# A change to a kernel

A Trainium2 kernel in raw Bass. Each change is traced through the code before it is run; then its result is given, and at the end why.

## The inputs

The reference program's inputs, by name, type and shape:

~~~text
x: float32 [2, 1024, 256]
ctx_1024: float32 [2, 154, 256]
fside_Bx16xSxS2_0: float32 [2, 16, 1024, 154]
mask_Bx16xSxS2_bk1: bool [2, 16, 1024, 154]
L0_attn_W_to: float32 [128, 256]
L0_attn_log_decay: float32 [64]
L0_attn_frequencies: float32 [64]
L0_attn_W_from: float32 [256, 128]
L0_attn_ln1_g: float32 [256]
L0_attn_ln1_b: float32 [256]
L0_attn_ln3_g: float32 [256]
L0_attn_ln3_b: float32 [256]
L0_attn_W_ffn1: float32 [1024, 256]
L0_attn_b_ffn1: float32 [1024]
L0_attn_W_ffn2: float32 [256, 1024]
L0_attn_b_ffn2: float32 [256]
L0_xattn_Wq: float32 [256, 256]
L0_xattn_bq: float32 [256]
L0_xattn_Wk: float32 [256, 256]
L0_xattn_bk: float32 [256]
L0_xattn_Wv: float32 [256, 256]
L0_xattn_bv: float32 [256]
L0_xattn_Wo: float32 [256, 256]
L0_xattn_bo: float32 [256]
L0_ffn_w1: float32 [1024, 256]
L0_ffn_conv_w: float32 [1024, 1, 3]
L0_ffn_conv_b: float32 [1024]
L0_ffn_w2: float32 [256, 1024]
L1_attn_Q: float32 [64, 256, 16]
L1_attn_K: float32 [64, 256, 16]
L1_attn_V: float32 [64, 256, 16]
L1_attn_W: float32 [256, 64, 16]
L1_xattn_q_weights: float32 [256, 16, 64]
L1_xattn_k_weights: float32 [256, 16, 64]
L1_xattn_v_weights: float32 [256, 16, 64]
L1_xattn_g_weights: float32 [256, 16, 64]
L1_xattn_g_bias: float32 [16, 64]
L1_xattn_o_weights: float32 [16, 64, 256]
L1_xattn_o_bias: float32 [256]
L1_ffn_w_gate: float32 [768, 256]
L1_ffn_w_up: float32 [768, 256]
L1_ffn_w_down: float32 [256, 768]
~~~

## The kernel

This version passes the check below. Parts that the changes do not touch are left out, as marked.

~~~python
from contextlib import ExitStack
import numpy as np
import concourse.bass as bass
from concourse import mybir
F32 = mybir.dt.float32
F32R = mybir.dt.float32r
BF16 = mybir.dt.bfloat16
U8 = mybir.dt.uint8
I16 = mybir.dt.int16
U16 = mybir.dt.uint16
ALU = mybir.AluOpType
ACT = mybir.ActivationFunctionType
AX = mybir.AxisListType
P = 128
B, S, D = 2, 1024, 256
# ... lines 16 to 43 left out
    def wait_ge(self, name, value):
        if value > self.met.get(name, 0):
            self.met[name] = value
            self.eng.wait_ge(self.sem(name), value)
# ... lines 48 to 155 left out
        bank, name, value = turn_room(k, L, T)
# ... lines 157 to 204 left out
        bank, half = turn_room(k, L, T)[0], net_half(L, T)
# ... lines 206 to 220 left out
        kind, srcs, dst, bank, by = k.flips[n]
# ... lines 222 to 259 left out
    kind, srcs, dst, bank, by = k.flips[n]
    bank = k.room.get(("flip", n), (bank,))[0]
    return k.PS[:, bank, :] if srcs[0].dtype == F32 else k.PS[:, bank, :].bitcast(BF16), srcs[0].shape[0], srcs[0].shape[1]
def flip_source(k, n):
    kind, srcs, dst, bank, by = k.flips[n]
# ... lines 265 to 545 left out
class Chain:
# ... lines 547 to 551 left out
    def offer(self, passed):
        close = 1 if passed >= 100 else 0
        while self.step and all(s in self.o.number for s in self.needs.get(self.step, ())):
            self.left -= passed
            passed = 0
# ... lines 557 to 570 left out
        for kind, wait in (*(beside if aside(L, t) else alone), ("put", 0)):
# ... lines 572 to 764 left out
        for kind, wait in (("sum", g["sum3"]), ("mean", 0), ("square", 0), ("root", 0), ("shift", g["shift3"]), ("side", 0)):
            yield wait, (kind, 3, T)
    else:
        for kind, wait in (("r", g["r3"]), ("stats", 0), ("aggr", 0), ("unit", 0)):
            yield wait, (kind, 3, T)
def near_tensor(e, w, k):
    sem, at, PS = k.sem, k.order.at, k.PS
# ... lines 772 to 862 left out
    sem, at, PS = k.sem, k.order.at, k.PS
# ... lines 864 to 901 left out
    sem, at, PS = k.sem, k.order.at, k.PS
# ... lines 903 to 1034 left out
    sem, at, PS = k.sem, k.order.at, k.PS
# ... lines 1036 to 1102 left out
    sem, at, PS = k.sem, k.order.at, k.PS
# ... lines 1104 to 1153 left out
    sem, at, a, PS = k.sem, k.order.at, k.a, k.PS
# ... lines 1155 to 1214 left out
    for n, (kind, srcs, dst, bank, by) in enumerate(k.flips):
# ... lines 1216 to 1229 left out
def causal_order(k):
# ... lines 1231 to 1237 left out
    rounds = causal_rounds()
    beside = [[] for _ in rounds]
# ... lines 1240 to 1254 left out
    for n in range(len(rounds)):
# ... lines 1256 to 1267 left out
    n = len(rounds) - 1
# ... lines 1269 to 1272 left out
    for step in o.steps:
# ... lines 1274 to 1289 left out
        for key, name, value in ends:
            if key in k.room:
                continue
# ... lines 1293 to 1296 left out
def tail_order(k):
# ... lines 1298 to 1320 left out
    rounds = len(chains) + 2
    for n in range(rounds):
        o.add(*[step for i, chain in enumerate(chains) if 0 <= n - i < 3 for step in chain[n - i]])
        for _ in range(len(extra) * (n + 1) // rounds - len(extra) * n // rounds):
            o.add(*extra[_ + len(extra) * n // rounds])
# ... lines 1326 to 1338 left out
class Rounds:
    def __init__(self):
        self.tiles = causal_rounds()
        self.before = [sum(len(x) for x in self.tiles[:n]) for n in range(len(self.tiles) + 1)]
    def places(self, n):
        start = 0
        for t, (u, qt) in enumerate(self.tiles[n]):
# ... lines 1346 to 1349 left out
    def passed(self, n, t, h):
        return 2 * self.before[n] + h * len(self.tiles[n]) + t + 1
    def slot(self, n, t=0):
        return n % 2 * 2 + t
def causal_column(n, t):
    tiles = causal_rounds()[n]
    return 1 - t if len(tiles) == 2 and tiles[0][0] == tiles[1][0] else t
# ... lines 1357 to 1359 left out
def causal_tensor(e, w, k):
    sem, at, PS, rounds = k.sem, k.order.at, k.PS, Rounds()
    def cq(u, blk):
        b, pair = u // HP, u % HP
        bank, name, value = k.room["cq", u, blk]
# ... lines 1365 to 1370 left out
        y.then_inc(sem("c.qmm"), 1)
    def ck(u, blk):
        b, pair = u // HP, u % HP
        bank, name, value = k.room["ck", u, blk]
        w.wait_ge(name, value)
        if u == 0:
            w.wait_ge("flip.scalar", k.first["ck"])
            w.wait_ge("ln.put", at("put", 4, 3 + 4 * blk))
        for c in range(DC):
            y = e.matmul(PS[:, bank, :], k.wqkv[1][:, c, pair * P:(pair + 1) * P], k.XT[:, c, b * S + blk * 512:b * S + (blk + 1) * 512], start=c == 0, stop=c == DC - 1)
        y.then_inc(sem("c.kmm"), 1)
    def cv(u, hf):
        b, pair = u // HP, u % HP
        bank, name, value = k.room["cv", u, hf]
        w.wait_ge(name, value)
        if u == 0:
            w.wait_ge("flip.scalar", k.first["cv"])
            w.wait_ge("ln.put", at("put", 4, 3 + 4 * hf))
        for q in range(4):
            t0 = b * S + (hf * 4 + q) * P
            for c in range(DC):
                y = e.matmul(PS[:, bank, q * P:(q + 1) * P], k.XT[:, c, t0:t0 + P], k.wqkv[2][:, c, pair * P:(pair + 1) * P], start=c == 0, stop=c == DC - 1)
        y.then_inc(sem("c.vmm"), 1)
    def cs(n):
        for t, u, qt, start in rounds.places(n):
            w.wait_ge("c.q", at("cq", u, qt // 4))
            w.wait_ge("c.k", at("ck", u, qt // 4))
            c0, c1 = start * P, (start + qt + 1) * P
            for lo in [c0] + ([512] if c0 < 512 < c1 else []):
                hi = min(c1, (lo // 512 + 1) * 512)
                for h in range(2):
                    if n:
                        w.wait_ge("c.exp", rounds.passed(n - 1, (len(rounds.tiles[n - 1]) - 1) * (lo // 512), h))
                    rows_ = slice(h * 64, (h + 1) * 64)
                    y = e.matmul(PS[:, 2 * h + lo // 512, lo % 512:lo % 512 + hi - lo], k.qT[u % 2][rows_, qt * P:(qt + 1) * P], k.kT[u % 2][rows_, lo - c0:hi - c0],
                                 start=True, stop=True, skip_group_check=True)
                    if hi == c1:
                        y.then_inc(sem("c.score"), 1)
    def ct(n):
        starts = [start for *_, start in rounds.places(n)]
        for i, group in enumerate(causal_groups(n)):
            bank, name, value = k.room["ct", n, i]
            w.wait_ge(name, value)
            for q, (h, t, j) in enumerate(group):
                w.wait_ge(("c.normal0", "c.normal1")[h], rounds.before[n] + t + 1)
                y = e.transpose(PS[:, bank, q * P:(q + 1) * P], k.px[n % 2][:, h, (starts[t] + j) * P:(starts[t] + j + 1) * P], k.ident[:, :])
            y.then_inc(sem("c.turn"), 1)
    def cp(n):
        for i in range(len(causal_groups(n))):
            by, m, _ = k.piece["ct", n, i]
            w.wait_ge("c.pT." + by, m)
        w.wait_ge("c.y", n)
        for t, u, qt, start in rounds.places(n):
            w.wait_ge("c.v", at("cv", u, qt // 4))
            c = causal_column(n, t) * P
            for j in range(qt + 1):
                for h in range(2):
                    y = e.matmul(PS[h * 64:(h + 1) * 64, 6, c:c + P], k.V[u % 2][:, j, h * 64:(h + 1) * 64], k.pT[n % 2][:, (1 - h) * BT + start + j, :],
                                 start=j == 0, stop=j == qt, skip_group_check=True)
        y.then_inc(sem("c.pv"), 1)
    def zout(T):
        t, bank = T % BT, T % 2
        w.wait_ge("c.y", ROUNDS * HP // 2 * (T // BT + 1))
        for by in ("scalar", "vector"):
            w.wait_ge("flip." + by, k.turned[by])
        if T < BT:
            bank, name, value = k.room["zout", T]
            w.wait_ge(name, value)
        elif t >= 2:
            w.wait_ge("ln.put", at("put", 5, T - 2))
        for p in range(HP):
            y = e.matmul(PS[:, bank, 0:D], k.YT[:, p, t * P:(t + 1) * P], k.WzT[:, p, :], start=p == 0, stop=p == HP - 1)
        y.then_inc(sem("c.zout"), 1)
    return {"cq": cq, "ck": ck, "cv": cv, "cs": cs, "ct": ct, "cp": cp, "zout": zout}
def causal_scalar(e, w, k):
    sem, at, PS, rounds = k.sem, k.order.at, k.PS, Rounds()
    def cq(u, blk):
        w.wait_ge("c.qmm", at("cq", u, blk))
        w.wait_ge("t2.conv", len(k.conv_pe))
        e.mul(k.qT[u % 2][:, blk * 512:(blk + 1) * 512], PS[:, k.room["cq", u, blk][0], :], -1.0 / 256).then_inc(sem("c.q"), 1)
# ... lines 1451 to 1463 stand in the diff
    def ct(n):
        for i in range(2):
            turned(n, i)
    def ctl(n):
        turned(n, 3)
    def turned(n, i):
        group, (_, _, m) = causal_groups(n)[i], k.piece["ct", n, i]
        w.wait_ge("c.turn", m)
        e.copy(k.pT[n % 2][:, 4 * i:4 * i + len(group), :].rearrange("p b q -> p (b q)"), PS[:, k.room["ct", n, i][0], 0:len(group) * P]).then_inc(sem("c.pT.scalar"), 1)
    def cy(n):
        tiles = rounds.tiles[n]
        (u, qt), (v, low) = tiles[0], tiles[-1]
        w.wait_ge("c.pv", n + 1)
        if len(tiles) == 1:
            e.copy(k.YT[:, u % HP, qt * P:(qt + 1) * P], PS[:, 6, 0:P]).then_inc(sem("c.y"), 1)
            return
        if u == v:
            dst = k.YT[:, u % HP, :].rearrange("p (t q) -> p t q", q=P)[:, low:qt + 1:qt - low, :]
        else:
            dst = k.YT[:, u % HP:v % HP + 1, qt * P:(qt + 1) * P]
        e.copy(dst, PS[:, 6, 0:2 * P].rearrange("p (t q) -> p t q", q=P)).then_inc(sem("c.y"), 1)
    return {"cq": cq, "cs": cs, "ce": ce, "ct": ct, "ctl": ctl, "cy": cy}
def causal_vector(e, w, k):
    sem, at, PS, rounds = k.sem, k.order.at, k.PS, Rounds()
    def wzp():
        w.wait_ge("load.wz", 16)
        for c in range(DC):
            e.tensor_copy(k.wzp[c].rearrange("p (h v) -> p h v", h=H), k.wz[:, c, :].rearrange("p (v h) -> p h v", h=H)).then_inc(sem("wzp"), 1)
    def ck(u, blk):
        w.wait_ge("c.kmm", at("ck", u, blk))
        w.wait_ge("t2.scale", 12)
        e.tensor_copy(k.kT[u % 2][:, blk * 512:(blk + 1) * 512], PS[:, k.room["ck", u, blk][0], :]).then_inc(sem("c.k"), 1)
    def cv(u, hf):
        w.wait_ge("c.vmm", at("cv", u, hf))
        w.wait_ge("t2.scale", 12)
        e.tensor_copy(k.V[u % 2][:, hf * 4:hf * 4 + 4, :].rearrange("p j v -> p (j v)"), PS[:, k.room["cv", u, hf][0], :]).then_inc(sem("c.v"), 1)
    earlier = {}
    def cs(n):
        w.wait_ge("zeroed", 4)
        w.wait_ge("c.exp", 2 * rounds.before[max(n - 1, 0)])
        for h in range(2):
            row = PS[:, 2 * h:2 * h + 2, :].rearrange("p b q -> p (b q)")
            for t, u, qt, start in rounds.places(n):
                slot, mid = rounds.slot(n, t), (start + qt) * P
                last, most = row[:, mid:mid + P], k.cm0[:, h, slot:slot + 1]
                w.wait_ge("c.score", rounds.scored(n, t if mid < 512 else len(rounds.tiles[n]) - 1, h))
                if qt:
                    earlier[n, t, h] = len(earlier) + 1
                    e.tensor_reduce(most, row[:, start * P:mid], AX.X, ALU.min).then_inc(sem("c.before"), 1)
                    w.wait_ge("c.before", earlier[n, t, h])
                e.tensor_tensor_reduce(last, last, k.cmask[:, :], 1.0, most if qt else -NEG, ALU.add, ALU.min, k.cnm[:, h, slot:slot + 1]).then_inc(sem("c.max"), 1)
    def ct(n):
        group, (_, _, m) = causal_groups(n)[2], k.piece["ct", n, 2]
        w.wait_ge("c.turn", m)
        e.tensor_copy(k.pT[n % 2][:, 8:8 + len(group), :].rearrange("p b q -> p (b q)"), PS[:, k.room["ct", n, 2][0], 0:len(group) * P]).then_inc(sem("c.pT.vector"), 1)
    def cn(n, h):
        many, slot = len(rounds.tiles[n]), rounds.slot(n)
        w.wait_ge("c.normal0", rounds.before[max(n - 1, 0)])
        w.wait_ge("c.exp", rounds.passed(n, many - 1, h))
        e.reciprocal(k.crl[:, h, slot:slot + many], k.cl[:, h, slot:slot + many]).then_inc(sem("c.rl"), 1)
        if h == 0:
            return
        w.wait_ge("c.rl", 2 * n + 2)
        for t, u, qt, start in rounds.places(n):
            x = k.px[n % 2][:, 1, start * P:(start + qt + 1) * P]
            e.tensor_scalar(x, x, k.crl[:, 1, slot + t:slot + t + 1], None, ALU.mult).then_inc(sem("c.normal1"), 1)
    def r(L, T):
        w.wait_ge("c.zout", at("zout", T))
        if T in OUTPUTS[LANES:]:
            w.wait_ge("ln.unit", at("unit", 5, OUTPUTS[OUTPUTS.index(T) - LANES]))
        e.scalar_tensor_tensor(k.r4[:, lane_of(5, T), :], PS[:, k.room["zout", T][0] if T < BT else T % 2, 0:D], 1.0 / 16, k.xt(T), ALU.mult, ALU.add).then_inc(sem("ln.r"), 1)
    return {"wzp": wzp, "ck": ck, "cv": cv, "cs": cs, "ct": ct, "cn": cn, "r5": r}
def causal_pool(e, w, k):
    sem, rounds = k.sem, Rounds()
    def setup():
        e.memset(k.cmask[:, :], 0.0).then_inc(sem("zeroed"), 1)
        w.wait_ge("zeroed", 3)
        e.affine_select(out=k.cmask[:, :], in_=k.cmask[:, :], compare_op=ALU.is_ge, fill=-NEG, base=0, pattern=[[-1, P]], channel_multiplier=1).then_inc(sem("zeroed"), 1)
    def cn(n, h):
        if h:
            return
        w.wait_ge("c.rl", 2 * n + 1)
        for t, u, qt, start in rounds.places(n):
            x, slot = k.px[n % 2][:, 0, start * P:(start + qt + 1) * P], rounds.slot(n, t)
# ... lines 1548 to 1636 left out
    sem, at, PS = k.sem, k.order.at, k.PS
# ... lines 1638 to 1661 left out
        bank, name, value = k.xroom["x.query", g, hf]
# ... lines 1663 to 1675 left out
        bank, name, value = k.xroom["x.turn", g, n]
# ... lines 1677 to 1683 left out
        bank, name, value = k.xroom["x.gate", g, hf]
# ... lines 1685 to 1715 left out
    sem, at, PS = k.sem, k.order.at, k.PS
# ... lines 1717 to 1734 left out
        bank = k.xroom["x.gate", g, hf][0]
# ... lines 1736 to 1744 left out
    sem, at, PS = k.sem, k.order.at, k.PS
    def value(b, p0):
        n, h0 = at("x.value", b, p0), p0 // 64
        bank = 6
# ... lines 1749 to 1887 left out
    sem, at, PS = k.sem, k.order.at, k.PS
# ... lines 1889 to 1978 left out
    sem, at, PS = k.sem, k.order.at, k.PS
# ... lines 1980 to 2003 left out
    sem, at, PS = k.sem, k.order.at, k.PS
# ... lines 2005 to 2074 left out
        k.PS = ctx.enter_context(nc.psum_tensor("PS", [P, 8, 512], F32))
        k.X = sb("X", [P, NT * D])
# ... lines 2077 to 2170 left out
~~~

## The check

Each version is built for the chip and then run in the instruction-level simulator with its race detector on. The run must end, and the outputs must be finite and agree with the reference within bounds. A version can fail by a data race, a semaphore race, a deadlock, NaN or inf, wrong values, a read of memory that it has not written, or a refusal by the build. The simulator fills memory that was never written with NaN and refuses most reads of bytes that still belong to an earlier tile.

## Change 1, to the kernel above

~~~diff
--- before.py
+++ after.py
@@ -1451,13 +1451,16 @@
     def cs(n):
         if n >= 2:
             w.wait_ge("c.turn", k.piece["ct", n - 2, len(causal_groups(n - 2)) - 1][2])
-        exps(n, 0)
+        exps(n, 0, (0,))
     def ce(n):
-        exps(n, 1)
-    def exps(n, h):
+        exps(n, 0, (1,))
+        exps(n, 1, (0, 1))
+    def exps(n, h, which):
         row = PS[:, 2 * h:2 * h + 2, :].rearrange("p b q -> p (b q)")
-        w.wait_ge("c.max", rounds.passed(n, len(rounds.tiles[n]) - 1, h))
         for t, u, qt, start in rounds.places(n):
+            if t not in which:
+                continue
+            w.wait_ge("c.max", rounds.passed(n, len(rounds.tiles[n]) - 1, h))
             c0, c1, slot = start * P, (start + qt + 1) * P, rounds.slot(n, t)
             e.activation(k.px[n % 2][:, h, c0:c1], row[:, c0:c1], ACT.Exp, scale=-1.0, bias=k.cnm[:, h, slot:slot + 1],
                          accum_out=k.cl[:, h, slot:slot + 1]).then_inc(sem("c.exp"), 1)
~~~

### Trace

1. The diff, in order.
- Scalar `cs(n)`: `exps(n, 0)` becomes `exps(n, 0, (0,))`.
- Scalar `ce(n)`: gains `exps(n, 0, (1,))` ahead of both h=1 tiles.
- `exps`: gains `which` and a `continue`; the `c.max` wait moves inside the loop. Touched: PSUM banks 0 to 3, `px[n % 2]`, `cnm`, `cl`, and semaphores `c.max` and `c.exp`. No shape or bank changes.

2. Does `c.exp` still count the same events? For two tiles the old issue order was (h0,t0), (h0,t1), (h1,t0), (h1,t1). The new order is identical, with the break one activation earlier. `passed` returns `2 * before[n] + h * len + t + 1`, so at n=0 with two tiles the values stay 1, 2, 3, 4. The Trainium skill gives ScalarE a strict FIFO queue, and the increments stay attached to the same activations. Every listener on `c.exp` names the same activation as before.

3. A round with one tile: `cs` emits t=0, `exps(n, 0, (1,))` emits nothing, and `ce` emits (h1,t0). The values are `2*before+1` and `2*before+2`. The empty call emits no wait, and the next call waits for h=1. No activation is lost or doubled.

4. Can the t=0 activation now meet VectorE in a bank? VectorE writes `last` in place for both tiles of h=0, and tiles may share bank 1. The moved wait is still `passed(n, len(rounds.tiles[n]) - 1, h)`, the last tile. With two tiles at n=0, h=0 it is 2, so both `tensor_tensor_reduce` writes have finished. For h=1 it is 4. VectorE then works in banks 2 and 3 while ScalarE reads 0 and 1. The retained last-tile index closes this. The second call's repeated wait is dropped by `if value > self.met.get(name, 0)`, after the queue has already met it.

5. Delayed read of h0,t1 against the next scores: PE `cs(n+1)` waits on `c.exp` at `passed(n, (len-1) * (lo // 512), h)`. For bank 1 with two tiles that is `passed(n, 1, 0)`, exactly the delayed activation. For bank 0 it is `passed(n, 0, 0)`. Could t=1 occupy bank 0? The layout in `places` is partly left out, but the old code had the same activation running after the same count, so this wait admits no event pair it did not admit before.

6. Small buffers. VectorE `cs(n+2)` overwrites the same-parity `cnm` slots after `c.exp` reaches `2 * before[n+1]`, which includes all of round n. `cl` for h=0 is read by `reciprocal` after `passed(n, many - 1, 0)`, so after the moved activation. Pool's `px` read follows `c.rl`. The wait on `c.turn` for round n-2 stands in `cs(n)` before either part, so the later write to `px[n % 2]` is also covered. VectorE's consumers wait on the activation itself, and Pool's follows it through `c.rl`.

7. Can the delay make a cycle? VectorE `cn(n, 0)` waits for `passed(n, many - 1, 0)`. Formerly `cs(n)` on ScalarE supplied it; now `ce(n)` does when there are two tiles. A cycle needs a ScalarE step between `cs(n)` and `ce(n)` that waits for VectorE work queued behind `cn(n, 0)`, or for Pool's `c.normal0` of round n.

8. Candidates for that step:
- `ct(n-1)` on ScalarE waits on `c.turn` of groups 0 and 1. PE `ct(n-1)` needs `c.normal0` and `c.normal1` of round n-1 and a room wait. Neither normal count depends on exps of round n. The room wait may name `c.pT.vector`.
- `cy` waits on `c.pv`, and PE `cp` waits for every pT piece of its round, VectorE's group 2 included. If `cy(m)` stood between, with VectorE's `ct(m)` behind `cn(n, 0)`, the machine would stop.
- `cq` waits for a PE product with its own room.

The step lists of `causal_order` at 1256 to 1267 are left out, so which of these stand there is not shown. No printed line forms the cycle.

9. Does `ce(n)` itself wait on anything behind `cn(n, 0)`? It needs `c.max` for h=1. VectorE `cs(n)` loops over both heads in one step, before `cn(n, 0)` if the step order follows the data. That closes this part without `cn`.

10. New operands: the same `activation` call, with its `accum_out`, scale, bias and `row` slices, so legality and space do not move.

11. Weighing: counts, bank ordering and buffer reuse all close on explicit waits. The riskiest access is the delayed h0,t1 read of bank 1, closed by PE's wait `passed(n - 1, (len(...) - 1) * (lo // 512), h)`. The residual risk is a deadlock through an unseen ScalarE step between `cs` and `ce`. The printed lines do not establish one, so a pass is forecast, with deadlock as the alternative.

Verdict before the run: it passes the check (chance of passing: 69 in 100).

### Result

The version passed the check. It also gave the right result on a Trainium2 chip.

## Why change 1 passed

A near version failed with a data race:

~~~text
PsumBankConflict: PSUM bank conflict (core 0): Activation READ(PS) and the earlier DVE READ(PS) both use PSUM bank 1, partitions 0-31, and nothing orders them: the earlier instruction is DVE instruction #2671 and engine Activation is only synchronized with DVE instructions through #2670.
Prior Instruction I-18294 : DVE TensorReduce out=[dt.float32@cm0_set+1:[[8, 128], [1, 1]]] in=[dt.float32@PS_set+640:[[4096, 128], [1, 256]]] op=AluOpType.min axis=AxisListType.X  update:S[c_before]++1
[cut]
~~~

From that version to this one:

~~~diff
--- before.py
+++ after.py
@@ -1461,5 +1461,5 @@
             if t not in which:
                 continue
-            w.wait_ge("c.max", rounds.passed(n, t, h))
+            w.wait_ge("c.max", rounds.passed(n, len(rounds.tiles[n]) - 1, h))
             c0, c1, slot = start * P, (start + qt + 1) * P, rounds.slot(n, t)
             e.activation(k.px[n % 2][:, h, c0:c1], row[:, c0:c1], ACT.Exp, scale=-1.0, bias=k.cnm[:, h, slot:slot + 1],
~~~

The riskiest point is a bank shared by two tiles of one head. VectorE's `cs` handles both tiles of h=0 while ScalarE may begin tile 0. The near version waited for `passed(n, t, h)`, which for t=0 covers only tile 0's `tensor_tensor_reduce`.

The message shows the next VectorE instruction, #2671, a `TensorReduce` reading 256 columns from `PS_set+640`. That is bank 1, columns 640 to 895, with output `cm0_set+1`: h=0, tile 1, start 5, qt 2. ScalarE was ordered only through #2670, likely tile 0's reduce. The ScalarE partner is likely tile 0's `Exp`, whose range, if it starts at column 0 and ends at 640, reaches columns 512 to 639 of bank 1. The columns are disjoint and both accesses are reads, yet the bank is the same.

The Trainium skill's PSUM page decides it: ScalarE and VectorE must not access one bank and quadrant together, reads included. Message and page agree.

The passing version keeps `rounds.passed(n, len(rounds.tiles[n]) - 1, h)`, so no `Exp` of a head starts before VectorE's last reduce of that head. Splitting `exps` keeps the activation order (h0,t0), (h0,t1), (h1,t0), (h1,t1), so the `c.exp` counts hold. PE's reuse of bank 1 waits on `passed(n - 1, 1, h)` for two tiles, the delayed activation for h=0.

The trace in hindsight. The forecast was right. Step 4 decided it: it named the retained last-tile index and recounted 2 for h=0 and 4 for h=1 at n=0 with two tiles, both correct. It spoke of VectorE's in-place writes; the near run shows that its reduce reads collide as well, and the same wait covers them.

Steps 5 and 8 rested on left-out lines: part of the layout in `places`, and the order of steps in `causal_order`. The pass settles both doubts for this schedule: no deadlock from moving tile 1 of h=0 into `ce`, and no reported conflict in bank 0. The chip run also gave the right result.

To carry over. When a ScalarE step that reads PSUM is split per tile, check that its wait covers VectorE's last access to every bank the tiles share, reads and disjoint columns included, and that the semaphore's increment order still matches the counts its listeners use.
